# Ordering of VectorE scratch reuse in both feed-forward blocks, and a marker semaphore at the batch barrier of the two-layer kernel

A Trainium2 kernel in raw Bass, reviewed for correctness before it was run.

## The reference

~~~python
import numpy as np
import jax
import jax.numpy as jnp
def _softmax(x, axis=-1):
    return jax.nn.softmax(x, axis=axis)
def _gelu(x):
    return jax.nn.gelu(x, approximate=True)
def _silu(x):
    return jax.nn.silu(x)
def _sigmoid(x):
    return jax.nn.sigmoid(x)
def _layernorm(x, axis=-1, eps=1e-05):
    m = jnp.mean(x, axis=axis, keepdims=True)
    v = jnp.var(x, axis=axis, keepdims=True)
    return (x - m) / jnp.sqrt(v + eps)
def _scatter_add(tgt, idx, src, axis=0):
    return tgt.at[idx].add(src)
def _segment_sum(src, seg, n):
    return jax.ops.segment_sum(src, seg, n)
kernel_name = 'mk_seq_preln_d2_jaxref_r4_440ab6'
def setup_inputs(seed: int=0):
    np.random.seed(seed)
    _w = jnp.asarray
    def _L0_attn_setup():
        import jax, jax.numpy as jnp
        import numpy as np
        B, N, E, H = (2, 512, 256, 16)
        D = E // H
        LN_EPS = 1e-05
        key = jax.random.key(seed)
        k1, k2 = jax.random.split(key)
        x = jax.random.normal(k1, (B, N, E), dtype=jnp.float32)
        gamma = jnp.ones((E,), dtype=jnp.float32)
        beta = jnp.zeros((E,), dtype=jnp.float32)
        w_qkv = jax.random.normal(k2, (3 * E, E), dtype=jnp.float32) * E ** (-0.5)
        return {'x': x, 'gamma': gamma, 'beta': beta, 'w_qkv': w_qkv}
    _L0_attn_in = _L0_attn_setup()
    def _L0_ffn_setup():
        import jax, jax.numpy as jnp
        import numpy as np
        BLOCK = 16
        _GRID = jnp.array([0.0, 0.5, 1.0, 1.5, 2.0, 3.0, 4.0, 6.0], dtype=jnp.float32)
        _MID = jnp.array([0.25, 0.75, 1.25, 1.75, 2.5, 3.5, 5.0], dtype=jnp.float32)
        def fp4_quant_dequant(x):
            shape = x.shape
            xb = x.reshape(shape[:-1] + (shape[-1] // BLOCK, BLOCK))
            scale = jnp.max(jnp.abs(xb), axis=-1, keepdims=True) / 6.0
            scale = jnp.maximum(scale, jnp.float32(1e-12))
            xn = xb / scale
            idx = jnp.searchsorted(_MID, jnp.abs(xn))
            q = _GRID[idx] * jnp.sign(xn) * scale
            return q.reshape(shape)
        def fp4_linear(x, w):
            xq = fp4_quant_dequant(x)
            wq = fp4_quant_dequant(w)
            return jnp.einsum('bsk,nk->bsn', xq, wq)
        key = jax.random.key(seed)
        k1, k2, k3, k4 = jax.random.split(key, 4)
        H, I = (256, 704)
        x = jax.random.normal(k1, (4, 1024, H), dtype=jnp.float32)
        w_gate = jax.random.normal(k2, (I, H), dtype=jnp.float32) * 0.02
        w_up = jax.random.normal(k3, (I, H), dtype=jnp.float32) * 0.02
        w_down = jax.random.normal(k4, (H, I), dtype=jnp.float32) * 0.02
        return {'x': x, 'w_gate': w_gate, 'w_up': w_up, 'w_down': w_down}
    _L0_ffn_in = _L0_ffn_setup()
    def _L1_attn_setup():
        import jax, jax.numpy as jnp
        import numpy as np
        D_MODEL = 256
        N_HEADS = 16
        WINDOW = 64
        SEQ = 1024
        BATCH = 1
        NEG_INF = -1e+30
        key = jax.random.key(seed)
        ks = jax.random.split(key, 5)
        scale = 0.02
        inp = {'x': jax.random.normal(ks[0], (BATCH, SEQ, D_MODEL), jnp.float32)}
        for i, name in enumerate(['Wq', 'Wk', 'Wv', 'Wo']):
            inp[name] = jax.random.normal(ks[1 + i], (D_MODEL, D_MODEL), jnp.float32) * scale
        for name in ['bq', 'bk', 'bv', 'bo']:
            inp[name] = jnp.zeros((D_MODEL,), jnp.float32)
        return inp
    _L1_attn_in = _L1_attn_setup()
    def _L1_ffn_setup():
        import jax, jax.numpy as jnp
        import numpy as np
        DIM = 256
        HIDDEN = 768
        SCALE = 1.0 / 127.0
        def _dequant(w_int, dtype):
            return w_int.astype(dtype) * jnp.asarray(SCALE, dtype)
        key = jax.random.key(seed)
        k_x, k_g, k_u, k_d = jax.random.split(key, 4)
        x = jax.random.normal(k_x, (4, 512, DIM), dtype=jnp.float32)
        w_gate = jax.random.randint(k_g, (HIDDEN, DIM), -127, 128, dtype=jnp.int32)
        w_up = jax.random.randint(k_u, (HIDDEN, DIM), -127, 128, dtype=jnp.int32)
        w_down = jax.random.randint(k_d, (DIM, HIDDEN), -127, 128, dtype=jnp.int32)
        return {'x': x, 'w_gate': w_gate, 'w_up': w_up, 'w_down': w_down}
    _L1_ffn_in = _L1_ffn_setup()
    _d = {'L0_attn_x': _L0_attn_in['x'], 'L0_attn_gamma': _L0_attn_in['gamma'], 'L0_attn_beta': _L0_attn_in['beta'], 'L0_attn_w_qkv': _L0_attn_in['w_qkv'], 'L0_ffn_w_gate': _L0_ffn_in['w_gate'], 'L0_ffn_w_up': _L0_ffn_in['w_up'], 'L0_ffn_w_down': _L0_ffn_in['w_down'], 'L1_attn_Wq': _L1_attn_in['Wq'], 'L1_attn_bq': _L1_attn_in['bq'], 'L1_attn_Wk': _L1_attn_in['Wk'], 'L1_attn_bk': _L1_attn_in['bk'], 'L1_attn_Wv': _L1_attn_in['Wv'], 'L1_attn_bv': _L1_attn_in['bv'], 'L1_attn_Wo': _L1_attn_in['Wo'], 'L1_attn_bo': _L1_attn_in['bo'], 'L1_ffn_w_gate': _L1_ffn_in['w_gate'], 'L1_ffn_w_up': _L1_ffn_in['w_up'], 'L1_ffn_w_down': _L1_ffn_in['w_down']}
    _x0 = _d['L0_attn_x']
    _d['L0_attn_x'] = jax.random.normal(jax.random.fold_in(jax.random.key(seed), 1), (8, 512, 256), dtype=_x0.dtype)
    del _x0
    return _d
def reference(L0_attn_x, L0_attn_gamma, L0_attn_beta, L0_attn_w_qkv, L0_ffn_w_gate, L0_ffn_w_up, L0_ffn_w_down, L1_attn_Wq, L1_attn_bq, L1_attn_Wk, L1_attn_bk, L1_attn_Wv, L1_attn_bv, L1_attn_Wo, L1_attn_bo, L1_ffn_w_gate, L1_ffn_w_up, L1_ffn_w_down):
    def _L0_attn_ref(x, gamma, beta, w_qkv):
        import jax, jax.numpy as jnp
        import numpy as np
        B, N, E, H = (2, 512, 256, 16)
        D = E // H
        LN_EPS = 1e-05
        b, n, e = x.shape
        h, d = (H, E // H)
        mu = jnp.mean(x, axis=-1, keepdims=True)
        var = jnp.mean(jnp.square(x - mu), axis=-1, keepdims=True)
        xn = (x - mu) * jax.lax.rsqrt(var + LN_EPS) * gamma + beta
        qkv = jnp.einsum('bne,fe->bnf', xn, w_qkv)
        q, k, v = jnp.split(qkv, 3, axis=-1)
        def to_heads(t):
            return t.reshape(b, n, h, d).transpose(0, 2, 1, 3)
        q = to_heads(q) * d ** (-0.5)
        k = to_heads(k)
        v = to_heads(v)
        sim = jnp.einsum('bhqd,bhkd->bhqk', q, k)
        causal_mask = jnp.triu(jnp.ones((n, n), dtype=bool), k=1)
        neg = -jnp.finfo(sim.dtype).max
        sim = jnp.where(causal_mask, neg, sim)
        attn = jax.nn.softmax(sim, axis=-1)
        out = jnp.einsum('bhqk,bhkd->bhqd', attn, v)
        return out.transpose(0, 2, 1, 3).reshape(b, n, h * d)
    def _L0_ffn_ref(x, w_gate, w_up, w_down):
        import jax, jax.numpy as jnp
        import numpy as np
        BLOCK = 16
        _GRID = jnp.array([0.0, 0.5, 1.0, 1.5, 2.0, 3.0, 4.0, 6.0], dtype=jnp.float32)
        _MID = jnp.array([0.25, 0.75, 1.25, 1.75, 2.5, 3.5, 5.0], dtype=jnp.float32)
        def fp4_quant_dequant(x):
            shape = x.shape
            xb = x.reshape(shape[:-1] + (shape[-1] // BLOCK, BLOCK))
            scale = jnp.max(jnp.abs(xb), axis=-1, keepdims=True) / 6.0
            scale = jnp.maximum(scale, jnp.float32(1e-12))
            xn = xb / scale
            idx = jnp.searchsorted(_MID, jnp.abs(xn))
            q = _GRID[idx] * jnp.sign(xn) * scale
            return q.reshape(shape)
        def fp4_linear(x, w):
            xq = fp4_quant_dequant(x)
            wq = fp4_quant_dequant(w)
            return jnp.einsum('bsk,nk->bsn', xq, wq)
        gate = fp4_linear(x, w_gate)
        y = fp4_linear(x, w_up)
        h = jax.nn.silu(gate) * y
        return fp4_linear(h, w_down)
    def _L1_attn_ref(x, Wq, bq, Wk, bk, Wv, bv, Wo, bo):
        import jax, jax.numpy as jnp
        import numpy as np
        D_MODEL = 256
        N_HEADS = 16
        WINDOW = 64
        SEQ = 1024
        BATCH = 1
        NEG_INF = -1e+30
        B, S, D = x.shape
        H = N_HEADS
        hd = D // H
        q = (x @ Wq + bq).reshape(B, S, H, hd).transpose(0, 2, 1, 3)
        k = (x @ Wk + bk).reshape(B, S, H, hd).transpose(0, 2, 1, 3)
        v = (x @ Wv + bv).reshape(B, S, H, hd).transpose(0, 2, 1, 3)
        scale = 1.0 / jnp.sqrt(jnp.asarray(hd, x.dtype))
        scores = jnp.einsum('bhqd,bhkd->bhqk', q, k) * scale
        i = jnp.arange(S)[:, None]
        j = jnp.arange(S)[None, :]
        allowed = (j <= i) & (i - j < WINDOW)
        scores = jnp.where(allowed, scores, NEG_INF)
        attn = jax.nn.softmax(scores, axis=-1)
        out = jnp.einsum('bhqk,bhkd->bhqd', attn, v)
        out = out.transpose(0, 2, 1, 3).reshape(B, S, D)
        return out @ Wo + bo
    def _L1_ffn_ref(x, w_gate, w_up, w_down):
        import jax, jax.numpy as jnp
        import numpy as np
        DIM = 256
        HIDDEN = 768
        SCALE = 1.0 / 127.0
        def _dequant(w_int, dtype):
            return w_int.astype(dtype) * jnp.asarray(SCALE, dtype)
        wg = _dequant(w_gate, x.dtype)
        wu = _dequant(w_up, x.dtype)
        wd = _dequant(w_down, x.dtype)
        gate = jnp.einsum('bsd,hd->bsh', x, wg)
        up = jnp.einsum('bsd,hd->bsh', x, wu)
        h = jax.nn.silu(gate) * up
        return jnp.einsum('bsh,dh->bsd', h, wd)
    x = L0_attn_x
    x = x + _L0_attn_ref(_layernorm(x, axis=-1), L0_attn_gamma, L0_attn_beta, L0_attn_w_qkv)
    x = x + _L0_ffn_ref(_layernorm(x, axis=-1), L0_ffn_w_gate, L0_ffn_w_up, L0_ffn_w_down)
    x = x + _L1_attn_ref(_layernorm(x, axis=-1), L1_attn_Wq, L1_attn_bq, L1_attn_Wk, L1_attn_bk, L1_attn_Wv, L1_attn_bv, L1_attn_Wo, L1_attn_bo)
    x = x + _L1_ffn_ref(_layernorm(x, axis=-1), L1_ffn_w_gate, L1_ffn_w_up, L1_ffn_w_down)
    return x
_drawn_inputs = setup_inputs
def setup_inputs(seed=0):
    import zlib
    import numpy as np
    out = dict(_drawn_inputs(seed))
    spreads = {'L0_attn_gamma': (1.0, 0.2),
     'L0_attn_beta': (0.0, 0.1),
     'L1_attn_bq': (0.0, 0.8),
     'L1_attn_bk': (0.0, 0.8),
     'L1_attn_bv': (0.0, 0.1),
     'L1_attn_bo': (0.0, 0.1)}
    factors = {'L1_attn_Wq': 8.0, 'L1_attn_Wk': 8.0}
    for name, (base, spread) in spreads.items():
        noise = np.random.default_rng([zlib.crc32(name.encode()), seed]).standard_normal(out[name].shape)
        drawn = base * np.exp(spread * noise) if base else spread * noise
        out[name] = jnp.asarray(drawn.astype(out[name].dtype))
    for name, factor in factors.items():
        out[name] = (out[name] * factor).astype(out[name].dtype)
    return out
~~~

## The kernel before

This version failed with a data race:

~~~text
RaceCondition: Single-core race (core 0)
WRITE(arena) without proper synchronization with prior op READ(arena) which is DVE instruction #185, but this WRITE is only synchronized with DVE instructions through #184.
Prior Instruction I-2340 : DVE TensorTensor wait:S[dve_chain]>=13 out=[dt.float32@xh_set:[[1024, 128], [1, 1024]]] in=[dt.float32@arena_set+1024:[[6144, 128], [1, 1024]], dt.float32@q_scale_set:[[64, 128], [1, 64], [0, 16]]] op=AluOpType.mult  update:S[xq_ready]++1
Current Instruction I-2342 : DVE Memset out=[dt.float32@arena_set+1472:[[6144, 128], [1, 64]]] mode=Const constant=0 
  Fil
~~~

Parts that the change does not touch are left out, as marked.

~~~python
from contextlib import ExitStack
import numpy as np
import concourse.bass as bass
from concourse import mybir
F32 = mybir.dt.float32
F32R = mybir.dt.float32r
BF16 = mybir.dt.bfloat16
I32 = mybir.dt.int32
ALU = mybir.AluOpType
ACT = mybir.ActivationFunctionType
AX_X = mybir.AxisListType.X
P = 128
NEG = -1e30
EPS = 1e-5
TINY_SCALE = 1e-12
ROUND_C = 1.5 * 2.0**22
TIE_DOWN = 1.0 - 2.0**-22
EXP_BITS = 0x7F800000
INT_SCALE = float(np.float32(1.0 / 127.0))
WINDOW = 64
BLK = 16
NH, HD = 16, 16
GH = 4
NG = NH // GH
# ... lines 25 to 27 left out
class Chain:
    def __init__(self, eng, sem):
        self.eng, self.sem, self.n = eng, sem, 0
    def link(self, ins):
        self.n += 1
        ins.then_inc(self.sem, 1)
        self.eng.wait_ge(self.sem, self.n)
def attention_order(a):
    jobs = 8 if a == 0 else 4
# ... lines 37 to 59 left out
def two_layers(nc, d, out):
    B, S, E = d["x"].shape
    T = S // P
    EC = E // P
    I0 = d["w_gu0"].shape[0] // 2
    NI0 = 2 * I0 // P
    IC0 = -(-I0 // P)
    I1 = d["w_gu1"].shape[1] // 2
    IC1 = I1 // P
    HALF = I0 // 2
    NBLK = I0 // BLK
    KQ = 3 * HD
    KS = 96
    SPAN = P + WINDOW
    assert T == 4 and EC == 2 and 2 * HALF == I0 and HALF % BLK == 0 and NI0 * P == 2 * I0
    ctx = ExitStack()
    with ctx:
        def sb(name, shape, dt=F32):
            return ctx.enter_context(nc.sbuf_tensor(name, shape, dt))
        def signal(name):
            return ctx.enter_context(nc.semaphore(name))
        w_qkv0 = [sb(f"w_qkv0_{p}", [P, EC, 3 * E], F32R) for p in "hl"]
        w_gu0 = [sb(f"w_gu0_{p}", [P, EC, 2 * I0], F32R) for p in "hl"]
        w_dn0 = [sb(f"w_dn0_{p}", [P, IC0, E], F32R) for p in "hl"]
        w_att1 = [sb(f"w_att1_{p}", [P, EC, 4 * E], F32R) for p in "hl"]
# ... lines 85 to 94 left out
        mask_k = sb("mask_k", [P, P], BF16)
        band_q = sb("band_q", [P, 3, SPAN], BF16)
        band_k = sb("band_k", [P, 2, SPAN], BF16)
        neg_half = sb("neg_half", [P, T])
        tok = sb("tok", [P, 3, T, E])
        x_in, xres, o_tok = (tok[:, i, :, :] for i in range(3))
        xh = sb("xh", [P, T, E])
        ln_st = sb("ln_st", [P, T, 6])
        ln_mv = sb("ln_mv", [P, T, 2])
        ln_ve = sb("ln_ve", [P, T])
        ln_rs = sb("ln_rs", [P, T])
        xT = [sb(f"xT_{p}", [P, EC, S], F32R) for p in "hl"]
        q_rows = [sb(f"q_rows{i}", [KS + 2, GH, S], F32R) for i in range(2)]
        k_rows = [sb(f"k_rows{i}", [KS + 2, GH, S], F32R) for i in range(2)]
        v_pad = sb("v_pad", [P, T, NH, 2 * HD])
        negm = [sb(f"negm{i}", [P, GH * T]) for i in range(2)]
        nm_hi = [sb(f"nm_hi{i}", [GH * T, P], F32R) for i in range(2)]
        nm_lo = [sb(f"nm_lo{i}", [GH * T, P], F32R) for i in range(2)]
        rsum = sb("rsum", [P, T, GH])
        oT_raw = sb("oT_raw", [P, S])
        A_F = 6 * 1024
        arena = sb("arena", [P, A_F])
        R_F = 2 * IC1 * S
        rarena = sb("rarena", [P, R_F], F32R)
        ps = ctx.enter_context(nc.psum_tensor("ps", [P, 8, 512], F32))
        probs = arena[:, :].rearrange("p (s n) -> p s n", n=1024)
        x_aff = arena[:, 0:EC * S].rearrange("p (c n) -> p c n", c=EC)
        qk_hi = rarena[:, 0:4 * S].rearrange("p (c n) -> p c n", c=4)
        qk_lo = rarena[:, 4 * S:8 * S].rearrange("p (c n) -> p c n", c=4)
        hT0 = [[rarena[:, (2 * i + p) * IC0 * P:(2 * i + p + 1) * IC0 * P].rearrange("p (c n) -> p c n", c=IC0)
                for p in range(2)] for i in range(2)]
        h1 = [rarena[:, p * IC1 * S:(p + 1) * IC1 * S].rearrange("p (c n) -> p c n", c=IC1) for p in range(2)]
        def take(off, n):
            return arena[:, off:off + n]
        hq = [take(i * IC0 * P, IC0 * P) for i in range(2)]
        o = 2 * IC0 * P
        h_raw = [take(o + i * I0, I0) for i in range(2)]
        o += 2 * I0
        f_tanh = take(o, HALF)
        o += HALF
        f_act = take(o, HALF)
        o += HALF
        Q_EXP, Q_SUM = take(o, I0), take(o + I0, I0)
        o += 2 * I0
        assert o <= A_F
        q_amax = sb("q_amax", [P, 64])
        q_scale = sb("q_scale", [P, 64])
        q_inv = sb("q_inv", [P, 64])
        QX_EXP, QX_SUM = take(0, T * E), take(T * E, T * E)
        g_tanh = [take(i * S, S) for i in range(2)]
        g_act = [take((2 + i) * S, S) for i in range(2)]
        g_h = [take((4 + i) * S, S) for i in range(2)]
        wq_stage = take(0, 2 * I0 * E // P)
        PQ_EXP, PQ_SUM = take(2816, I0), take(2816 + I0, I0)
        pq_xn = take(2816 + 2 * I0, I0)
        wd_stage = xh[:, :, :].rearrange("p t e -> p (t e)")
        wd_stage2 = take(2816 + 3 * I0, I0)
        stage = tok[:, :, :, :].rearrange("p a t e -> p (a t e)")
        assert stage.shape[-1] >= EC * 2 * I1
        w1_stage = v_pad[:, :, :, :].rearrange("p a b c -> p (a b c)")
        batch_end = signal("batch_end")
        batch_go = signal("batch_go")
        x_loaded = signal("x_loaded")
        stored = signal("stored")
        prep = signal("prep_dma_a")
        prep_gu = signal("prep_dma_gu")
        prep_dn = signal("prep_dma_dn")
        prep_w1 = signal("prep_dma_w1")
        prep_i = signal("prep_dma_i")
        prep_j = signal("prep_dma_j")
        names = ["dve_chain", "act_chain", "pool_chain", "stats", "moments", "rstd", "xh_ready", "xT_ps", "aff_ready",
                 "xT_hi", "xT_ready", "qk_ps", "v_ps", "qk_hi_ready", "qk_ready", "v_ready", "rows_in0",
                 "rows_in1", "rows_free", "scores", "max_done", "nm_ps", "nm_split", "nm_in0", "nm_in1",
                 "exps", "probs_ready", "pv_done", "oT_ready", "oT_tok", "o_ready", "x_att", "xq_ready",
                 "gu_ps", "tanh_ready", "act_ready", "h_ready", "hq_ready", "hT_ps", "hT_hi", "hT_ready",
                 "dn_ps", "x_ffn", "wo_ps", "xb_ready", "h1_hi", "h1_ready"]
        sems = {n: signal(n) for n in names}
        nums = sorted(s.num for s in sems.values())
        assert nums == list(range(nums[0], nums[0] + len(nums)))
        (dve_chain, act_chain, pool_chain, stats, moments, rstd, xh_ready, xT_ps, aff_ready, xT_hi, xT_ready, qk_ps,
         v_ps, qk_hi_ready, qk_ready, v_ready, rows_in0, rows_in1, rows_free, scores, max_done, nm_ps,
         nm_split, nm_in0, nm_in1, exps, probs_ready, pv_done, oT_ready, oT_tok, o_ready, x_att, xq_ready,
         gu_ps, tanh_ready, act_ready, h_ready, hq_ready, hT_ps, hT_hi, hT_ready, dn_ps, x_ffn, wo_ps,
         xb_ready, h1_hi, h1_ready) = (sems[n] for n in names)
        rows_in, nm_in = (rows_in0, rows_in1), (nm_in0, nm_in1)
        block = ctx.enter_context(nc.Block())
        NJ = (8, 4)
        RING = 3
        PSLOTS = 6
        SP_GU, SP_U, SP_D = 2, 4, 6
        def finish_batch(eng, b):
            eng.drain().then_inc(batch_end, 1)
            eng.wait_ge(batch_go, b + 1)
        def quantise(eng, link, xn, src, dst, exp_b, sum_b, floor):
            n = src.shape[-1]
            nb = n // BLK
            def blk(ap):
                return ap.rearrange("p (n d) -> p n d", d=BLK)
            def per_block(ap):
                return ap[:, 0:nb].unsqueeze(2).to_broadcast([P, nb, BLK])
            link(eng.tensor_reduce(q_amax[:, 0:nb], blk(src), AX_X, ALU.max, apply_absolute_value=True))
            link(eng.tensor_scalar(q_scale[:, 0:nb], q_amax[:, 0:nb], 1.0 / 6.0, floor, ALU.mult, ALU.max))
            link(eng.reciprocal(q_inv[:, 0:nb], q_scale[:, 0:nb]))
            link(eng.tensor_scalar(q_inv[:, 0:nb], q_inv[:, 0:nb], TIE_DOWN, None, ALU.mult))
            link(eng.tensor_tensor(blk(xn), blk(src), per_block(q_inv), ALU.mult))
            link(eng.tensor_scalar(exp_b.bitcast(I32), xn.bitcast(I32), EXP_BITS, None, ALU.bitwise_and))
            link(eng.tensor_scalar(exp_b, exp_b, 1.0, None, ALU.max))
            link(eng.scalar_tensor_tensor(sum_b, exp_b, ROUND_C, xn, ALU.mult, ALU.add))
            link(eng.scalar_tensor_tensor(sum_b, exp_b, -ROUND_C, sum_b, ALU.mult, ALU.add))
            return eng.tensor_tensor(blk(dst), blk(sum_b), per_block(q_scale), ALU.mult)
        @block.sync
        def _(sp):
            sp.dma_start(wq_stage.rearrange("p (i e) -> p i e", e=E),
                         d["w_gu0"].rearrange("(i p) e -> p i e", p=P)).then_inc(prep_gu, 16)
            sp.dma_start(wd_stage[:, 0:I0], d["w_dn0"][0:P, :]).then_inc(prep_dn, 16)
            sp.dma_start(wd_stage2[:, 0:I0], d["w_dn0"][P:2 * P, :]).then_inc(prep_dn, 16)
            sp.dma_start(stage[:, 0:EC * 3 * E].rearrange("p (c n) -> p c n", c=EC),
                         d["w_qkv0"].rearrange("(c p) n -> p c n", p=P)).then_inc(prep, 16)
            sp.dma_start(stage[:, EC * 3 * E:EC * 3 * E + IC1 * E].bitcast(I32).rearrange("p (c n) -> p c n", c=IC1),
                         d["w_dn1"].rearrange("(c p) n -> p c n", p=P)).then_inc(prep_i, 16)
            sp.dma_start(w1_stage.rearrange("p (c n) -> p c n", c=EC),
                         d["w_att1"].rearrange("(c p) n -> p c n", p=P)).then_inc(prep_w1, 16)
            for ap, src in ((gamma, "gamma"), (beta, "beta"), (b_qk, "b_qk"), (b_v, "b_v"), (b_o, "b_o")):
                sp.dma_start(ap[:, :], d[src]).then_inc(prep, 16)
            sp.wait_ge(xb_ready, 4)
            sp.dma_start(stage[:, :].bitcast(I32).rearrange("p (c n) -> p c n", c=EC),
                         d["w_gu1"].rearrange("(c p) n -> p c n", p=P)).then_inc(prep_j, 16)
            finish_batch(sp, 0)
            with sp.Fori(0, B) as b:
                sp.dma_start(x_in[:, :, :], d["x"][bass.ds(b, 1), :, :].rearrange("o (t p) e -> p (o t) e", p=P))\
                  .then_inc(x_loaded, 16)
                def load_rows(a, g):
                    par, c = g % 2, 2 * (g // 2)
                    sp.wait_ge(qk_ready, 4 * a + c + 2)
                    if g >= 2:
                        sp.wait_ge(rows_free, NG * a + g - 1)
                    lo = (g % 2) * 64
                    for row, (qs, ks) in enumerate(((qk_hi, qk_hi), (qk_hi, qk_lo), (qk_lo, qk_hi))):
                        r = slice(row * HD, (row + 1) * HD)
                        sp.dma_start(q_rows[par][r, :, :].bitcast(F32), qs[lo:lo + 64, c, :].bitcast(F32)).then_inc(rows_in[par], 16)
                        sp.dma_start(k_rows[par][r, :, :].bitcast(F32), ks[lo:lo + 64, c + 1, :].bitcast(F32)).then_inc(rows_in[par], 16)
                def load_negmax(a, g):
                    par = g % 2
                    sp.wait_ge(nm_split, 2 * (NG * a + g + 1))
                    for row, src in ((KS, nm_hi[par]), (KS + 1, nm_lo[par])):
                        sp.dma_start(q_rows[par][row:row + 1, :, :].bitcast(F32), src[:, :].bitcast(F32)).then_inc(nm_in[par], 16)
                for a in range(2):
                    load_rows(a, 0)
                    load_rows(a, 1)
                    load_negmax(a, 0)
                    for g in range(1, NG):
                        load_negmax(a, g)
                        if g + 1 < NG:
                            load_rows(a, g + 1)
                finish_batch(sp, b + 1)
        @block.gpsimd
        def _(pool):
            pc = Chain(pool, pool_chain)
            pool.memset(neg_half[:, :], -0.5)
            pool.memset(identb[:, :], 0.0)
            for m in (mask_q, mask_k):
                pool.memset(m[:, :], 0.0)
            pool.memset(band_q[:, :, :], 0.0)
            pool.memset(band_k[:, :, :], 0.0)
            pc.link(pool.memset(ident[:, :], 0.0))
            def keep(ap, base, step, cm, op=ALU.is_ge, fill=NEG):
                pc.link(pool.affine_select(out=ap, in_=ap, compare_op=op, fill=fill, base=base,
                                           pattern=[[step, ap.shape[-1]]], channel_multiplier=cm))
            keep(ident[:, :], 0, -1, 1, ALU.not_equal, 1.0)
            keep(identb[:, :], 0, -1, 1, ALU.not_equal, 1.0)
            keep(mask_q[:, :], 0, -1, 1)
            keep(mask_k[:, :], 0, 1, -1)
            for i in range(3):
                keep(band_q[:, i, :], WINDOW, -1, 1)
                keep(band_q[:, i, :], -1, 1, -1)
            keep(band_q[:, 0, :], -WINDOW, 1, 0)
            for i in range(2):
                keep(band_k[:, i, :], 0, 1, -1)
                keep(band_k[:, i, :], WINDOW - 1, -1, 1)
            pool.drain().then_inc(x_att, 1)
            pool.wait_ge(batch_end, 4)
            pool.sem_clear(range(nums[0], nums[-1] + 1))
            pool.drain().then_inc(batch_go, 1)
            with pool.Fori(0, B) as b:
                pc = Chain(pool, pool_chain)
                def rstd_of(n):
                    pool.wait_ge(moments, T * (n + 1))
                    pc.link(pool.tensor_scalar(ln_ve[:, :], ln_mv[:, :, 1], EPS, None, ALU.add))
                    pool.tensor_tensor(ln_rs[:, :], ln_ve[:, :], neg_half[:, :], ALU.pow).then_inc(rstd, 1)
                rstd_of(0)
                rstd_of(1)
                for g in range(NG):
                    pool.wait_ge(o_ready, g + 1)
                    cols = slice(g * GH * HD, (g + 1) * GH * HD)
                    pool.tensor_tensor(xres[:, :, cols], x_in[:, :, cols], o_tok[:, :, cols], ALU.add)\
                        .then_inc(x_att, 1)
                rstd_of(2)
                rstd_of(3)
                pool.wait_ge(xh_ready, 4 * T)
                pool.tensor_tensor(xres[:, :, :], xres[:, :, :],
                                   b_o[:, :].unsqueeze(1).to_broadcast([P, T, E]), ALU.add).then_inc(xb_ready, 1)
                rstd_of(4)
                for c in range(IC1):
                    pool.wait_ge(h1_hi, c + 1)
                    pool.tensor_tensor(h1[1][:, c, :], g_h[c % 2], h1[0][:, c, :].bitcast(F32), ALU.subtract)\
                        .then_inc(h1_ready, 1)
                pool.wait_ge(x_ffn, 2 * T)
                pool.dma_start(out[bass.ds(b, 1), :, :].rearrange("o (t p) e -> p (o t) e", p=P),
                               xres[:, :, :]).then_inc(stored, 16)
                pool.wait_ge(stored, b * 16 + 16)
                pool.wait_ge(batch_end, b * 4 + 8)
                pool.sem_clear(range(nums[0], nums[-1] + 1))
                pool.drain().then_inc(batch_go, 1)
        @block.tensor
        def _(pe):
            pe.wait_ge(x_att, 1)
            for n, (c, i0, i1) in enumerate([(c, i, min(i + 4, NI0)) for c in range(EC) for i in range(0, NI0, 4)]):
                pe.wait_ge(xq_ready, 4)
                if n >= 4:
                    pe.wait_ge(hT_ready, n - 3)
                for i in range(i0, i1):
                    last = pe.transpose(ps[:, n % 4, (i - i0) * P:(i - i0 + 1) * P],
                                        wq_stage[:, i * E + c * P:i * E + (c + 1) * P], ident[:, :])
                last.then_inc(hT_ps, 1)
            pe.wait_ge(xq_ready, 6)
            for ci in range(IC0):
                rows = min(P, I0 - ci * P)
                if ci >= 4:
                    pe.wait_ge(hT_ready, 6 + ci - 3)
                for n, st in enumerate((wd_stage, wd_stage2)):
                    last = pe.transpose(ps[0:rows, 4 + ci % 4, n * P:(n + 1) * P], st[:, ci * P:ci * P + rows],
                                        ident[:, :])
                last.then_inc(hT_ps, 1)
            finish_batch(pe, 0)
            with pe.Fori(0, B) as b:
                PASSES = ((0, 0), (0, 1), (1, 0))
                def transposes(s, src, waits):
                    for t in range(T):
                        if waits is not None:
                            pe.wait_ge(*waits(t))
                        for c in range(EC):
                            ins = pe.transpose(ps[:, c, t * P:(t + 1) * P], src[:, t, c * P:(c + 1) * P], ident[:, :])
                            if t == T - 1:
                                ins.then_inc(xT_ps, 1)
                def qkv(a, w):
                    for ci in range(4):
                        col = (ci % 2) * E + (ci // 2) * P
                        n = 0
                        for c in range(EC):
                            if ci == 0:
                                pe.wait_ge(xT_ready, (0, 4)[a] + c + 1)
                            for wp, xp in PASSES:
                                last = pe.matmul(ps[:, 2 + ci, :], w[wp][:, c, col:col + P], xT[xp][:, c, :],
                                                 start=(n == 0), stop=(n == 5))
                                n += 1
                        last.then_inc(qk_ps, 1)
                    for tp in range(2):
                        for t in (2 * tp, 2 * tp + 1):
                            n = 0
                            for c in range(EC):
                                for xp, wp in PASSES:
                                    last = pe.matmul(ps[:, 6 + tp, (t % 2) * E:(t % 2 + 1) * E],
                                                     xT[xp][:, c, t * P:(t + 1) * P], w[wp][:, c, 2 * E:3 * E],
                                                     start=(n == 0), stop=(n == 5))
                                    n += 1
                        last.then_inc(v_ps, 1)
                def attend(a):
                    nj = NJ[a]
                    max0, exp0 = (0, NG * NJ[0])[a], (0, NG * NJ[0])[a]
                    users = []
                    done = {"max": max0, "exp": exp0}
                    def pair(kind):
                        j = len(users)
                        if j >= RING:
# ... lines 369 to 460 left out
                attend(0)
                transposes(1, xh, lambda t: (xq_ready, 1))
                def gate_up0(u):
                    t, half = u // 2, u % 2
                    if u == 0:
                        pe.wait_ge(xT_ready, 4)
                    if u >= 2:
                        pe.wait_ge(h_ready, u - 1)
                    for bank, col in ((SP_GU + u % 2, half * HALF), (SP_U + u % 2, I0 + half * HALF)):
                        n = 0
                        for c in range(EC):
# ... lines 472 to 476 left out
                def down0(t):
# ... lines 478 to 480 left out
                    for c in range(IC0):
                        last = pe.transpose(ps[:, SP_D + c // 3, (c % 3) * P:(c % 3 + 1) * P],
                                            hq[t % 2][:, c * P:(c + 1) * P], ident[:, :])
                    last.then_inc(hT_ps, 1)
                    pe.wait_ge(hT_ready, t + 1)
# ... lines 486 to 517 left out
                for u in range(IC1):
                    if u >= 2:
                        pe.wait_ge(h_ready, 2 * T + u - 1)
                    for bank, col in ((SP_GU + u % 2, u * P), (SP_U + u % 2, I1 + u * P)):
                        n = 0
# ... lines 523 to 543 left out
        def _(act):
# ... lines 545 to 558 left out
            for ci in range(IC0):
                rows = min(P, I0 - ci * P)
                act.wait_ge(hT_ps, 6 + ci + 1)
                if ci == IC0 - 1:
# ... lines 563 to 565 left out
            with act.Fori(0, B) as b:
# ... lines 567 to 637 left out
                def h1_hi_of(c):
                    act.wait_ge(h_ready, 2 * T + c + 1)
                    copy(h1[0][:, c, :], g_h[c % 2]).then_inc(h1_hi, 1)
                for c in range(IC1):
# ... lines 642 to 651 left out
        def _(dve):
            ch = Chain(dve, dve_chain)
            tt = dve.tensor_tensor
            for r in (*q_rows, *k_rows):
                dve.memset(r[:, :, :].bitcast(F32), 0.0)
            ch.link(dve.memset(w_dn0[0][:, IC0 - 1, :].bitcast(F32), 0.0))
            ch.link(dve.memset(w_dn0[1][:, IC0 - 1, :].bitcast(F32), 0.0))
            for r in k_rows:
                last = dve.memset(r[KS:KS + 2, :, :].bitcast(F32), 1.0)
            last.then_inc(qk_ps, 2)
            for n in range(6):
                if n == 0:
                    dve.wait_ge(prep_gu, 16)
                if n == 4:
                    dve.wait_ge(prep_dn, 32)
                w = wq_stage[:, n * I0:(n + 1) * I0] if n < 4 else (wd_stage, wd_stage2)[n - 4][:, 0:I0]
                last = quantise(dve, ch.link, pq_xn, w, w, PQ_EXP, PQ_SUM, TINY_SCALE)
                last.then_inc(xq_ready, 1)
                dve.wait_ge(xq_ready, n + 1)
            dve.wait_ge(xT_hi, 1)
            dve.wait_ge(prep, 96)
            tt(w_qkv0[1][:, :, :], stage[:, 0:EC * 3 * E].rearrange("p (c n) -> p c n", c=EC),
               w_qkv0[0][:, :, :].bitcast(F32), ALU.subtract).then_inc(xb_ready, 3)
            dve.wait_ge(xT_hi, 2)
            ch.link(tt(w_att1[1][:, :, :], w1_stage.rearrange("p (c n) -> p c n", c=EC),
                       w_att1[0][:, :, :].bitcast(F32), ALU.subtract))
            dve.memset(v_pad[:, :, :, :], 1.0)
# ... lines 679 to 683 left out
            for ci in range(IC0):
                rows = min(P, I0 - ci * P)
                dve.wait_ge(hT_hi, 6 + ci + 1)
                tt(w_dn0[1][0:rows, ci, :], ps[0:rows, 4 + ci % 4, 0:2 * P], w_dn0[0][0:rows, ci, :].bitcast(F32),
                   ALU.subtract).then_inc(hT_ready, 1)
            finish_batch(dve, 0)
            with dve.Fori(0, B) as b:
                ch = Chain(dve, dve_chain)
                def norm(n, src):
                    for t in range(T):
# ... lines 694 to 706 left out
                def attend(a):
# ... lines 708 to 713 left out
                                                           qk_hi[:, ci, :].bitcast(F32), ALU.add, ALU.subtract)
                        ins.then_inc(qk_ready, 1)
                    if a == 1:
                        for t in range(T):
                            if t % 2 == 0:
                                dve.wait_ge(v_ps, 2 + t // 2 + 1)
                            tt(v_pad[:, t, :, 0:HD],
                               ps[:, 6 + t // 2, (t % 2) * E:(t % 2 + 1) * E].rearrange("p (h d) -> p h d", d=HD),
                               b_v[:, :].rearrange("p (h d) -> p h d", d=HD), ALU.add).then_inc(v_ready, 1)
                    nj = NJ[a]
                    ring = 0
                    m = (0, NG * NJ[0])[a]
                    for kind, g, k in attention_order(a):
                        par = g % 2
                        if kind == "exp":
                            ring += 1
                        elif kind == "max":
                            s = 2 * (ring % RING)
                            ring += 1
                            m += 1
                            dve.wait_ge(scores, m)
                            dst = negm[par][:, :].rearrange("p (h t) -> p h t", t=T)
                            if a == 0:
                                t, hp = k // 2, k % 2
                                dve.tensor_reduce(dst[:, 2 * hp:2 * hp + 2, t], ps[:, s:s + 2, 0:P * (t + 1)], AX_X,
                                                  ALU.max, negate=True).then_inc(max_done, 1)
                            else:
                                dve.tensor_reduce(dst[:, k, :].rearrange("p (a t) -> p a t", a=2),
                                                  ps[:, s:s + 2, 0:2 * SPAN].rearrange("p a (t n) -> p a t n", n=SPAN),
                                                  AX_X, ALU.max, negate=True).then_inc(max_done, 1)
                        elif kind == "negmax":
                            i = NG * a + g
                            dve.wait_ge(nm_ps, i + 1)
                            if i >= 2:
                                dve.wait_ge(nm_in[par], 32 * (i // 2))
                            dve.tensor_copy(nm_hi[par][:, :], ps[0:GH * T, 7, 0:P]).then_inc(nm_split, 1)
                            dve.wait_ge(nm_split, 2 * i + 1)
                            tt(nm_lo[par][:, :], ps[0:GH * T, 7, 0:P], nm_hi[par][:, :].bitcast(F32), ALU.subtract)\
                                .then_inc(nm_split, 1)
                        elif kind == "out":
                            i = NG * a + g
                            dve.wait_ge(oT_tok, i + 1)
                            o4 = ps[:, 7, :].rearrange("p (t j n) -> p t j n", t=T, j=GH)
                            ch.link(dve.reciprocal(rsum[:, :, :], o4[:, :, :, HD]))
                            tt(o_tok[:, :, g * GH * HD:(g + 1) * GH * HD].rearrange("p t (j n) -> p t j n", n=HD),
                               o4[:, :, :, 0:HD], rsum[:, :, :].unsqueeze(3).to_broadcast([P, T, GH, HD]),
                               ALU.mult).then_inc(o_ready, 1)
                dve.wait_ge(x_loaded, b * 16 + 16)
                norm(0, x_in)
                dve.wait_ge(xh_ready, T)
                norm(1, xh)
                for c in range(EC):
                    dve.wait_ge(xT_ps, c + 1)
                    dve.tensor_scalar(x_aff[:, c, :], ps[:, c, :], gamma[:, c:c + 1], beta[:, c:c + 1],
                                      ALU.mult, ALU.add).then_inc(aff_ready, 1)
                x_lo(0)
                attend(0)
                dve.wait_ge(x_att, NG)
                norm(2, xres)
                dve.wait_ge(xh_ready, 3 * T)
                flat = xh[:, :, :].rearrange("p t e -> p (t e)")
                quantise(dve, ch.link, flat, flat, flat, QX_EXP, QX_SUM, TINY_SCALE).then_inc(xq_ready, 1)
                for i in range(2):
                    dve.memset(hq[i][:, I0:], 0.0)
                x_lo(1)
                def h_lo(t):
                    dve.wait_ge(hT_hi, t + 1)
                    tt(hT0[t % 2][1].rearrange("p (a c) n -> p a (c n)", a=2), ps[:, SP_D:SP_D + 2, 0:3 * P],
                       hT0[t % 2][0].rearrange("p (a c) n -> p a (c n)", a=2).bitcast(F32), ALU.subtract)\
                        .then_inc(hT_ready, 1)
                def residual0(t):
                    dve.wait_ge(dn_ps, t + 1)
                    dve.scalar_tensor_tensor(xres[:, t, :], ps[:, t % 2, 0:E], 0.5, xres[:, t, :],
                                             ALU.mult, ALU.add).then_inc(x_ffn, 1)
                for u in range(2 * T):
                    t, half = u // 2, u % 2
                    dve.wait_ge(tanh_ready, u + 1)
                    dve.scalar_tensor_tensor(f_act, f_tanh, 1.0, ps[:, SP_GU + u % 2, 0:HALF], ALU.add, ALU.mult)\
                        .then_inc(act_ready, 1)
                    dve.wait_ge(act_ready, u + 1)
                    tt(h_raw[t % 2][:, half * HALF:(half + 1) * HALF], f_act, ps[:, SP_U + u % 2, 0:HALF], ALU.mult)\
                        .then_inc(h_ready, 1)
                    if half == 1:
                        dve.wait_ge(h_ready, u + 1)
                        if t >= 2:
                            dve.wait_ge(hT_ps, t - 1)
                        quantise(dve, ch.link, h_raw[t % 2], h_raw[t % 2], hq[t % 2][:, 0:I0], Q_EXP, Q_SUM,
                                 2 * TINY_SCALE).then_inc(hq_ready, 1)
                        dve.wait_ge(hq_ready, t + 1)
                        if t >= 1:
                            h_lo(t - 1)
                            residual0(t - 1)
                h_lo(T - 1)
                residual0(T - 1)
                dve.wait_ge(x_ffn, T)
                norm(3, xres)
                x_lo(2)
                attend(1)
                x_lo(3)
                dve.wait_ge(xb_ready, 1)
                for tp in range(2):
                    dve.wait_ge(wo_ps, tp + 1)
                    ch.link(tt(xres[:, 2 * tp:2 * tp + 2, :], ps[:, 2 + tp, :].rearrange("p (t e) -> p t e", t=2),
                               xres[:, 2 * tp:2 * tp + 2, :], ALU.add))
                norm(4, xres)
                x_lo(4)
                for c in range(IC1):
                    dve.wait_ge(tanh_ready, 2 * T + c + 1)
                    if c >= 2:
                        dve.wait_ge(h1_ready, c - 1)
                    dve.scalar_tensor_tensor(g_act[c % 2], g_tanh[c % 2], 1.0, ps[:, SP_GU + c % 2, :],
                                             ALU.add, ALU.mult).then_inc(act_ready, 1)
                    dve.wait_ge(act_ready, 2 * T + c + 1)
                    tt(g_h[c % 2], g_act[c % 2], ps[:, SP_U + c % 2, :], ALU.mult).then_inc(h_ready, 1)
                for tp in range(2):
                    dve.wait_ge(dn_ps, T + tp + 1)
                    for t in (2 * tp, 2 * tp + 1):
                        dve.scalar_tensor_tensor(xres[:, t, :], ps[:, 6 + tp, (t % 2) * E:(t % 2 + 1) * E],
                                                 0.5 * INT_SCALE**3, xres[:, t, :], ALU.mult, ALU.add)\
                           .then_inc(x_ffn, 1)
                finish_batch(dve, b + 1)
def by_group(w):
    return w.reshape(*w.shape[:-1], NG, GH, HD).swapaxes(-1, -2).reshape(w.shape)
def kernel(L0_attn_x, L0_attn_gamma, L0_attn_beta, L0_attn_w_qkv, L0_ffn_w_gate, L0_ffn_w_up, L0_ffn_w_down,
           L1_attn_Wq, L1_attn_bq, L1_attn_Wk, L1_attn_bk, L1_attn_Wv, L1_attn_bv, L1_attn_Wo, L1_attn_bo,
           L1_ffn_w_gate, L1_ffn_w_up, L1_ffn_w_down):
    import concourse.bacc as bacc
    from concourse.bass_utils import run_bass_kernel_spmd
    def cols(v):
        return np.asarray(v).reshape(-1, P).T
    E = np.asarray(L0_attn_x).shape[-1]
    wt = np.asarray(L0_attn_w_qkv).T
    bq, bk = cols(by_group(np.asarray(L1_attn_bq))), cols(by_group(np.asarray(L1_attn_bk)))
    arrays = {
        "x": L0_attn_x,
        "gamma": cols(L0_attn_gamma),
        "beta": cols(L0_attn_beta),
        "w_qkv0": np.concatenate([by_group(wt[:, 0:E]), by_group(wt[:, E:2 * E]), wt[:, 2 * E:]], axis=1),
        "w_gu0": np.concatenate([np.asarray(L0_ffn_w_gate), np.asarray(L0_ffn_w_up)], axis=0),
        "w_dn0": L0_ffn_w_down,
        "w_att1": np.concatenate([by_group(np.asarray(L1_attn_Wq)), by_group(np.asarray(L1_attn_Wk)),
                                  np.asarray(L1_attn_Wv), np.asarray(L1_attn_Wo)], axis=1),
        "b_qk": np.stack([bq[:, 0], bk[:, 0], bq[:, 1], bk[:, 1]], axis=1),
        "b_v": np.broadcast_to(np.asarray(L1_attn_bv)[None, :], (P, E)),
        "b_o": np.broadcast_to(np.asarray(L1_attn_bo)[None, :], (P, E)),
        "w_gu1": np.concatenate([np.asarray(L1_ffn_w_gate).T, np.asarray(L1_ffn_w_up).T], axis=1),
        "w_dn1": np.asarray(L1_ffn_w_down).T,
    }
    arrays = {f"in_{k}": np.ascontiguousarray(v) for k, v in arrays.items()}
    nc = bacc.Bacc("TRN2", target_bir_lowering=False, num_devices=1)
    d = {k[3:]: nc.dram_tensor(k, v.shape, mybir.dt.from_np(v.dtype), kind="ExternalInput").ap()
         for k, v in arrays.items()}
    shape = np.asarray(L0_attn_x).shape
    out = nc.dram_tensor("out_x", shape, F32, kind="ExternalOutput").ap()
    two_layers(nc, d, out)
    return run_bass_kernel_spmd(nc, [arrays], core_ids=[0]).results[0]["out_x"]
~~~

## The change

The change makes VectorE wait for its own earlier readers before it reuses scratch in the shared `arena`: the padding columns of `hq` after the activation quantiser, `f_act` in layer 0 and `g_act` in layer 1. The waits reuse `xq_ready` and `h_ready`, which already count the instructions concerned, and `dve_chain`, which now also counts the two memsets. At every batch boundary each engine also increments a new semaphore, `batch_seen`, right after its barrier wait. That gives the wait an instruction of its own before the loop turns or the semaphores are cleared.

~~~diff
--- before.py
+++ after.py
@@ -153,8 +153,9 @@
         assert stage.shape[-1] >= EC * 2 * I1
         w1_stage = v_pad[:, :, :, :].rearrange("p a b c -> p (a b c)")
         batch_end = signal("batch_end")
         batch_go = signal("batch_go")
+        batch_seen = signal("batch_seen")
         x_loaded = signal("x_loaded")
         stored = signal("stored")
         prep = signal("prep_dma_a")
         prep_gu = signal("prep_dma_gu")
@@ -184,8 +185,9 @@
         SP_GU, SP_U, SP_D = 2, 4, 6
         def finish_batch(eng, b):
             eng.drain().then_inc(batch_end, 1)
             eng.wait_ge(batch_go, b + 1)
+            eng.sem_inc(batch_seen, 1)
         def quantise(eng, link, xn, src, dst, exp_b, sum_b, floor):
             n = src.shape[-1]
             nb = n // BLK
             def blk(ap):
@@ -272,8 +274,9 @@
                 keep(band_k[:, i, :], 0, 1, -1)
                 keep(band_k[:, i, :], WINDOW - 1, -1, 1)
             pool.drain().then_inc(x_att, 1)
             pool.wait_ge(batch_end, 4)
+            pool.sem_inc(batch_seen, 1)
             pool.sem_clear(range(nums[0], nums[-1] + 1))
             pool.drain().then_inc(batch_go, 1)
             with pool.Fori(0, B) as b:
                 pc = Chain(pool, pool_chain)
@@ -302,8 +305,9 @@
                 pool.dma_start(out[bass.ds(b, 1), :, :].rearrange("o (t p) e -> p (o t) e", p=P),
                                xres[:, :, :]).then_inc(stored, 16)
                 pool.wait_ge(stored, b * 16 + 16)
                 pool.wait_ge(batch_end, b * 4 + 8)
+                pool.sem_inc(batch_seen, 1)
                 pool.sem_clear(range(nums[0], nums[-1] + 1))
                 pool.drain().then_inc(batch_go, 1)
         @block.tensor
         def _(pe):
@@ -772,10 +776,11 @@
                 norm(2, xres)
                 dve.wait_ge(xh_ready, 3 * T)
                 flat = xh[:, :, :].rearrange("p t e -> p (t e)")
                 quantise(dve, ch.link, flat, flat, flat, QX_EXP, QX_SUM, TINY_SCALE).then_inc(xq_ready, 1)
+                dve.wait_ge(xq_ready, 1)
                 for i in range(2):
-                    dve.memset(hq[i][:, I0:], 0.0)
+                    ch.link(dve.memset(hq[i][:, I0:], 0.0))
                 x_lo(1)
                 def h_lo(t):
                     dve.wait_ge(hT_hi, t + 1)
                     tt(hT0[t % 2][1].rearrange("p (a c) n -> p a (c n)", a=2), ps[:, SP_D:SP_D + 2, 0:3 * P],
@@ -787,8 +792,10 @@
                                              ALU.mult, ALU.add).then_inc(x_ffn, 1)
                 for u in range(2 * T):
                     t, half = u // 2, u % 2
                     dve.wait_ge(tanh_ready, u + 1)
+                    if u >= 1:
+                        dve.wait_ge(h_ready, u)
                     dve.scalar_tensor_tensor(f_act, f_tanh, 1.0, ps[:, SP_GU + u % 2, 0:HALF], ALU.add, ALU.mult)\
                         .then_inc(act_ready, 1)
                     dve.wait_ge(act_ready, u + 1)
                     tt(h_raw[t % 2][:, half * HALF:(half + 1) * HALF], f_act, ps[:, SP_U + u % 2, 0:HALF], ALU.mult)\
@@ -820,8 +827,9 @@
                 for c in range(IC1):
                     dve.wait_ge(tanh_ready, 2 * T + c + 1)
                     if c >= 2:
                         dve.wait_ge(h1_ready, c - 1)
+                        dve.wait_ge(h_ready, 2 * T + c - 1)
                     dve.scalar_tensor_tensor(g_act[c % 2], g_tanh[c % 2], 1.0, ps[:, SP_GU + c % 2, :],
                                              ALU.add, ALU.mult).then_inc(act_ready, 1)
                     dve.wait_ge(act_ready, 2 * T + c + 1)
                     tt(g_h[c % 2], g_act[c % 2], ps[:, SP_U + c % 2, :], ALU.mult).then_inc(h_ready, 1)
~~~

## The check

The check is the build for the chip, then a run in the instruction-level simulator with its race detector on. The run must end, and the outputs must be finite and agree with the reference within bounds. The ways it can end:

A. it passes
B. a data race: two accesses to the same memory (SBUF, PSUM or DRAM) that nothing orders, a PSUM bank conflict among them
C. a semaphore race: a wait that different increments can meet, or an increment or clear that is not ordered with a wait and can change what the wait sees
D. deadlock or hang: instructions wait on each other for ever, whether the build finds the cycle, the simulator stops, or the run times out
E. NaN or inf turns up in an output or on the way
F. wrong values: finite, but they differ from the reference by more than the check allows
G. a read of memory that was never written or still holds another tile's data, or an access out of bounds
H. the build refuses the kernel: no space, an operand or instruction that the hardware rules do not allow, or a check of the builder such as low-precision accumulation
I. the chip stops the program with an error

## The review, before the run

The detector wants a semaphore even between two VectorE instructions: the failure was a VectorE memset over bytes that the preceding VectorE op still read. Every reuse after that point therefore needs a wait that covers the last reader.

**Reported place.** `QX_SUM` is arena 1024..2048. `hq[1][:, I0:]` is 1472..1536 and `hq[0][:, I0:]` is 704..768, inside `QX_EXP`. The quantiser's last op increments `xq_ready`, which was cleared after setup, so `dve.wait_ge(xq_ready, 1)` means exactly that op. The same wait covers `h_raw[0]` (1536..2240), which also overlaps `QX_SUM`. The linked memsets precede `hq_ready`, on which PE waits.

**Layer 0 loop, u = 0..7.**
- `f_act` is one buffer, last read by the `tt` that raises `h_ready` to u. The new `wait_ge(h_ready, u)` covers it and is already reachable, so it cannot deadlock.
- `h_raw[t % 2]` was last read by the quantiser of t-2, closed by `hq_ready`.
- `hq[t % 2]` is read by PE at t-2, closed by `wait_ge(hT_ps, t - 1)`.
- `q_scale` and `Q_SUM` are last read by the op that raises `hq_ready`, which is waited on.
- `h_lo(t)` runs after `residual0(t-1)`, so `hT0[t % 2][1]` and the down bank `t % 2` are free by then.
- PSUM banks 2..5 are guarded by PE's `h_ready, u - 1`.

**Layer 1 loop, c = 0..5.**
- `h_ready` enters at 2T = 8, and the `tt` of c-2 raises it to 2T + c - 1, the value waited on before `g_act` is rewritten.
- `g_h` is released by `h1_ready, c - 1`. Pool first waits on `h1_hi`, so the ACT copy is covered too.

**Norms and residuals.**
- `ln_ve` and `ln_rs` on Pool are ordered through `moments`, because VectorE passes `rstd` before its next norm.
- Pool's `b_o` add waits for `xh_ready, 4 * T`, and VectorE then waits for `xb_ready`.
- `o_tok` is rewritten in layer 1 only after `x_att, NG`.
- The final `xres` updates follow norm 4 through PE and ACT.

**Row DMAs.** `rows_free` guards `q_rows` and `k_rows` within a layer. `load_negmax(a, g)` follows `load_rows(a, g)` in SP order, so rows 96..97 are free. In layer 1, groups 0 and 1 are ordered by `qk_ready`, which comes after all layer 0 matmuls.

**Batch barrier.** Four engines raise `batch_end`: 4 after setup, then 4b + 8, as Pool waits. `batch_go` reaches b + 2, as `finish_batch(eng, b + 1)` asks. `stored` and `x_loaded` reach 16(b + 1). The new semaphore is allocated outside `names`, so `nums` stays consecutive and it is never cleared. Nothing waits on `batch_seen`, so unordered increments of it satisfy nobody. The clear still follows the `batch_end` wait in Pool order, and the other engines are parked on `batch_go`.

**Numerics.** The diff changes no arithmetic. `ROUND_C` has ulp 0.5, which gives steps 0.5, 1 and 2 for exponents 1, 2 and 4, and `TIE_DOWN` sends ties to the lower value as `searchsorted` does. The factor 2 from `(1 + tanh)` is undone by 0.5 and by `2 * TINY_SCALE`. A few FP4 threshold flips are possible but should be small.

**Least trust.** The ACT feed-forward code, which is not shown, deserves the least. `f_tanh` has one buffer, and PE's `h_ready` guard alone would let ACT overwrite it one unit early, so ACT must wait on `act_ready`. The previous run also stopped before this code, layer 1 and the first in-loop barrier. Against that, the visible protocol is consistent, and the added waits go beyond the reported line.

Chances: A 63%, B 15%, C 5%, D 5%, E 1%, F 6%, G 2%, H 2%, I 1%.

Forecast: A

## The result

The version passed the check.

## Why

The earlier run decides the first place. Its tool text names a VectorE `TensorTensor` that waits for `dve_chain` at 13 and raises `xq_ready`. In a batch, four `out` links in `attend(0)` and nine in `quantise` give that 13, if the omitted lines of `norm`, `x_lo` and `attend` link nothing. The instruction is then the last op of the activation quantiser. It reads `QX_SUM`, arena 1024 to 2048.

The write at `arena_set+1472` is `hq[1][:, I0:]`: 768 + 704 = 1472, 64 elements long. `hq[0][:, I0:]`, at 704, lies in `QX_EXP`. The last op that reads `QX_EXP` is linked, so that write was already ordered; the run named only the second.

**The repair.** `dve.wait_ge(xq_ready, 1)` stands before both memsets. It means what it says because `xq_ready` is in `names`, so Pool's `sem_clear` takes the six increments of setup away before the loop. Left uncleared, it would be met at once and order nothing. The wait also covers the later write of `h_raw[0]`, 1536 to 2240.

**`f_act`.** There is one buffer for eight units. On even `u` from 2 on, the previous trip had already run `dve.wait_ge(h_ready, u + 1)`, with its own smaller `u`, inside `if half == 1`. On odd `u` no visible VectorE line waited for the `tt` of the unit before. The new `dve.wait_ge(h_ready, u)` does. Asking for `u + 1` there would make VectorE wait for an increment that its own later `tt` gives: a hang.

**`g_act`.** Two buffers alternate. Before trip c, the `tt` of c-2 has raised `h_ready` to 2T + c - 1, the value now awaited. By the lines, `h1_ready, c - 1` already implied this: Pool waits for `h1_hi`, and ScalarE's copy waits for `h_ready`. Whether the detector would have accepted that longer chain is not run.

**Chained memsets.** `ch.link(...)` raises `dve_chain` once more per memset. `ch.n` follows in the code of the loop body, whose `Chain` starts at zero, and the clear takes `dve_chain` back to zero before each batch, so counts and waits agree.

**Batch barrier.** Four increments of `batch_end` per batch meet `b * 4 + 8`, and `batch_go` reaches b + 2. `batch_seen` is allocated before the run of `names`, so the assertion on consecutive numbers holds. It is outside the cleared range and nothing waits on it, so its increments release nobody.

**Numerics.** The diff alters no arithmetic. The outputs passed the comparison, so any flips at FP4 thresholds stayed within the bounds.

**What is not settled.** Several edits came together, and the earlier run stopped at its first race. Whether the waits on `f_act` and `g_act`, the links on the memsets, or `batch_seen` were needed to pass is not run. The earlier run got through the setup barrier without `batch_seen`; an in-loop barrier without it is not run. That ScalarE respects the single `f_tanh` rests on the pass, since its lines are among those left out.

## On a chip

The pass does not settle how a chip's results fall near the FP4 thresholds: the Trainium skill, "ScalarE: Activation LUTs", describes activation functions as table approximations with error budgets, and nothing shown compares simulator and chip there. The skill's "VectorE: DVE Perf Modes" measures stale same-engine reads after a write when no semaphore stands between; the repaired hazard is a write after a read, so whether the old version would have gone wrong on a chip is open.

## The review in hindsight

The forecast was right. The deciding step was to turn `take` offsets into arena ranges and tie the wait to one instruction: "so `dve.wait_ge(xq_ready, 1)` means exactly that op". That accounted for the reported race, and the same method was carried to the reuse of `f_act` and `g_act` with values of `h_ready`. The barrier was counted too, and `batch_seen` was cleared of suspicion because nothing waits on it.

Two points could have been sharper. For `f_act` the review says the new wait "covers it" but does not separate the trips: only odd units lacked a visible wait, because `if half == 1` already waits for `h_ready`. For `g_act` it treats the new wait as the guard, though the path from `h_ready` through `h1_hi` to `h1_ready` already implied that order. Neither affects the forecast.

"A few FP4 threshold flips are possible but should be small" was stated without a number; the pass bears it out only as far as the bounds of the check go.

## What to carry to other kernels

When views of one scratch arena overlap, write out each view's start and end and find the earlier readers and writers of those bytes, instructions of the same engine included; in the earlier run the race detector refused a VectorE write after an unsynchronised VectorE read. A reused semaphore is a guard only if the awaited value cannot be reached before those accesses are done, so check clears and earlier increments too. After one such race is reported, walk the later reuses of scratch as well, since a run that stops at the first race says nothing about code it never reached.
